# A change to a kernel

A Trainium2 kernel in raw Bass. Each change is traced through the code before it is run; then its result is given, and at the end why.

## The inputs

From the reference program:

~~~python
kernel_name = 'mk_xattn_seq_d2_seqx_r4_0fff61'
~~~

The reference program's inputs, by name, type and shape:

~~~text
x: float32 [16, 256, 512]
ctx_2048: float32 [16, 256, 512]
L0_xattn_w_q: float32 [512, 512]
L0_xattn_w_k: float32 [512, 512]
L0_xattn_w_v: float32 [512, 512]
L0_xattn_w_o: float32 [512, 512]
L0_xattn_alpha: float32 []
L1_xattn_theta_w: float32 [128, 256]
L1_xattn_theta_b: float32 [128]
L1_xattn_phi_w: float32 [128, 256]
L1_xattn_phi_b: float32 [128]
L1_xattn_g_w: float32 [128, 256]
L1_xattn_g_b: float32 [128]
L1_xattn_w_w: float32 [256, 128]
L1_xattn_w_b: float32 [256]
L1_xattn_bn_gamma: float32 [256]
L1_xattn_bn_beta: float32 [256]
L1_xattn_bn_mean: float32 [256]
L1_xattn_bn_var: float32 [256]
~~~

## The kernel

This version passes the check below. Parts that the changes do not touch are left out, as marked.

~~~python
from contextlib import ExitStack
import numpy as np
import concourse.bass as bass
from concourse import mybir
from concourse.alu_op_type import AluOpType as ALU
ACT = mybir.ActivationFunctionType
AX = mybir.AxisListType
F32 = mybir.dt.float32
F32R = mybir.dt.float32r
P = 128
B, L, S, H = 16, 256, 256, 512
CI = 128
PAIRS = B // 2
KH, KL, KS = H // P, L // P, S // P
EPS = 1e-5
IDLE_PRODUCTS = 8
SQUARE = 32
BLOCKS = P // SQUARE
SCALE = float(H) ** -0.5
W_B, GAMMA, BETA, MEAN, VAR, THETA_B, PHI_B, G_B, N_COL = 0, 2, 4, 6, 8, 10, 11, 12, 13
ROW_PHI_B, ROW_GAMMA, ROW_VAR, ROW_ALPHA, N_ROW = 0, CI, CI + L, CI + 2 * L, CI + 2 * L + 1
def two_stage_cross_attention(nc, x, x_t, ctx_n, ctx_t, w_q, w_k, w_v, w_o_t, g_w, phi_n, phi_w_t, theta_w_t,
                              w_w_t, cols, rows, out):
    with ExitStack() as stack:
        def sb(name, shape, dt=F32):
            return stack.enter_context(nc.sbuf_tensor(name, shape, dt))
        def split(name, shape):
            return sb(name + "_hi", shape, F32R), sb(name + "_lo", shape, F32R)
        def sem(name):
            return stack.enter_context(nc.semaphore(name))
# ... lines 31 to 46 left out
        moved = nc.dram_tensor("moved", [2, BLOCKS, BLOCKS, SQUARE, KL * KS * SQUARE], F32).ap()
        gram_moved = nc.dram_tensor("gram_moved", [2, BLOCKS, BLOCKS, SQUARE, KS * KS * SQUARE], F32).ap()
        phi_moved = nc.dram_tensor("phi_moved", [BLOCKS, BLOCKS, SQUARE, 2 * KS * SQUARE], F32).ap()
        u = split("u", [P, 2 * KS, CI])
        t1 = split("t1", [P, 2, L])
        theta = split("theta", [P, 2, H])
        qk = split("qk", [P, KH, H])
        ov = split("ov", [P, KH, H])
        phi_w = split("phi_w", [P, KS, CI])
        theta_w = split("theta_w", [P, KL, CI])
        wg_sides = sb("wg_sides", [P, KS, 2, L], F32R)
        wg = wg_sides[:, :, 0], wg_sides[:, :, 1]
        g_bias = sb("g_bias", [P, CI])
        wg_bias = sb("wg_bias", [P, L])
        gram_raw = sb("gram_raw", [P, 2, KS, S])
        gram = split("gram", [P, KS, 2, S])
        phi_rows = sb("phi_rows", [P, S])
        sum_sides = sb("sum_sides", [P, KS, 2, 2], F32R)
        col = sb("col", [P, N_COL])
        row = sb("row", [P, N_ROW])
        std_col = sb("std_col", [P, KL])
        bn_col = sb("bn_col", [P, KL])
# ... lines 69 to 77 left out
        sums_moved = nc.dram_tensor("sums_moved", [2, P, KS], F32).ap()
        sum_rows = row[:, ROW_GAMMA:ROW_GAMMA + 2 * S].rearrange("p (b s) -> p b s", b=2)
        pT_raw = probs[:].rearrange("p b t (q a) -> p b (t q) a", a=P).rearrange(
            "p b q (x a) -> p b q x a", a=SQUARE)
        setup_raw = blocks[:].rearrange("p b j x a -> p (b j x a)")
        phi_raw = setup_raw[:, 0:KS * CI].rearrange("p (k n) -> p k n", k=KS)
        theta_raw = setup_raw[:, KS * CI:KS * CI + KL * CI].rearrange("p (k n) -> p k n", k=KL)
        setup_rows = probs[:].rearrange("p b t s -> p (b t s)")
        std_row, bn_row = setup_rows[:, 0:L], setup_rows[:, L:2 * L]
        t1_raw = blocks[:, 0].rearrange("p j x a -> p (j x a)").rearrange("p (b l) -> p b l", b=2)
        late_raw = phi_blocks[:].rearrange("p j x a -> p (j x a)")
        g_raw, ww_raw = late_raw[:, 0:S], late_raw[:, S:S + L]
        early_u = [t[:].rearrange("p x n -> p (x n)") for t in u]
        g_parts = [t[:, 0:S] for t in early_u]
        g_bias_parts = [t[:, S:S + CI] for t in early_u]
        ww_parts = [t[:, 0] for t in t1]
        def by_k(t):
            return t.rearrange("p a k n -> p (a k) n")
        def as_k(t):
            return t.rearrange("p b k l -> p (b k l)").rearrange("p (k n) -> p k n", k=KH)
        wk_raw, wq_raw = by_k(xb[:]), as_k(cT_raw[:])
        wv_raw, wo_raw = as_k(xT_raw[:]), by_k(c_raw[:])
        t_flat = t_sides[:].rearrange("p k b h s -> p (k b h s)")
        wk = [t_flat[:, n * KH * H:(n + 1) * KH * H].rearrange("p (k n) -> p k n", k=KH) for n in range(2)]
# ... lines 102 to 104 left out
        banks = stack.enter_context(nc.psum_tensor("bank", [P, 8, 512], F32))
        bank = [banks[:, n] for n in range(8)]
        SCORE_BANK = [slice(0, 2), slice(4, 6)]
        VO_BANK = [[2, 3], [6, 7]]
        PHI_BANK, FIRST_PHI_BANK, FIRST_V_BANK = 2, 6, 7
        DELTA_BANK = [[2, 3], [4, 5]]
        TT_BANK = [2, 4, 0, 7]
        THETA_BANK = [3, 5]
        T1_BANK = slice(4, 6)
        OUT_BANK = [[1, 6], [4, 5]]
        GRAM_BANK = [[0, 1], [6, 7]]
        WG_BANK, WG_BIAS_BANK = 3, 2
        FIRST_T1_BANK = slice(6, 8)
        LAST_T1_BANK = [slice(4, 5), 2]
        LAST_THETA_BANK = [0, 1]
        LAST_OUT_BANK = [[6, 7], slice(4, 6), slice(2, 4)]
        OV_ORDER = [2, 3, 0, 1]
        WEIGHT_HALF = [slice(0, H // 2), slice(H // 2, H)]
        w_loaded = [None] + [sem(f"w_loaded{n}") for n in range(1, 2 * KH)]
        first_lhs_loaded = [sem(f"first_lhs_loaded{n}") for n in range(2)]
        first_rhs_loaded = [sem(f"first_rhs_loaded{n}") for n in range(2)]
        first_rhs_hi = sem("first_w_rhs_hi")
        params_loaded = sem("params_loaded")
        small_w_loaded = sem("small_w_loaded")
# ... lines 129 to 136 left out
        cT_hi, cT_lo = sem("cT_hi_made"), sem("cT_lo_made")
        c_summed = sem("c_summed")
        phi_rows_loaded = sem("phi_rows_loaded")
        sums_stored, sums_loaded = sem("c_sums_stored"), sem("c_sums_loaded")
        sums_weighted = sem("c_sums_weighted")
        sums_hi, sums_lo = sem("c_sums_hi_made"), sem("c_sums_lo_made")
        first_v_done, first_v_opened = sem("first_v_done"), sem("first_v_opened")
        var_made, std_made = sem("var_made"), sem("std_made")
        bn_step, ww_scaled = sem("bn_step"), sem("ww_scaled")
        ones_made = sem("ones_made")
        g_bias_made = sem("g_bias_made")
        wg_factor_hi, wg_factor_lo = sem("wg_factor_hi_made"), sem("wg_factor_lo_made")
        wg_done, wg_hi, wg_lo = sem("wg_done"), sem("wg_hi_made"), sem("wg_lo_made")
        wg_bias_made = sem("wg_bias_made")
        qk_done, qk_hi, qk_lo = sem("qk_done"), sem("qk_hi_made"), sem("qk_lo_made")
        ov_done, ov_hi, ov_lo = sem("ov_done"), sem("ov_hi_made"), sem("ov_lo_made")
        tT_done, tT_hi, tT_lo = sem("tT_done"), sem("tT_hi_made"), sem("tT_lo_made")
        gram_done, cross_copied = sem("gram_done"), sem("gram_cross_copied")
        corner_added, gram_read = sem("gram_corner_added"), sem("gram_read")
        gram_blocks_made = sem("gram_blocks_made")
# ... lines 157 to 179 left out
        def counts(eng, p, per_pair, offsets):
            return {n: per_pair * p + n if isinstance(p, int) else eng.snap(per_pair * p + n) for n in offsets}
        block = stack.enter_context(nc.Block())
        @block.sync
        def _(sp):
            def load_chunk(n, pairs):
                for dst, src, k in pairs:
                    sp.dma_start(dst[:, k, :], src[k * P:(k + 1) * P, :]).then_inc(w_loaded[n], 16)
            def load_xT(p):
                sp.dma_start(xT_raw[:], x_t[p]).then_inc(xT_loaded, 16)
            def load_cT(p):
                sp.dma_start(cT_raw[:], ctx_t[p]).then_inc(cT_loaded, 16)
            def load_c(p):
                sp.dma_start(c_raw[:], ctx_n[p]).then_inc(c_loaded, 16)
            def load_x(p, b):
                sp.dma_start(xb[:, b], x[p, :, b]).then_inc(x_loaded[b], 16)
            def store(p, b):
                sp.dma_start(out[p, :, b], xb[:, b]).then_inc(stored[b], 16)
            def send(scratch, squares, done):
                sp.dma_start(scratch.rearrange("j q i n -> (q i) j n"),
                             squares.rearrange("p j x a -> p j (x a)")).then_inc(done, 16)
            def fetch(dst, scratch, landed):
                for j in range(BLOCKS):
                    sp.dma_start(dst[j * SQUARE:(j + 1) * SQUARE].rearrange("p q x a -> p q (x a)"),
                                 scratch[j].rearrange("q i n -> i q n")).then_inc(landed, 16)
# ... lines 205 to 208 left out
            for k in range(2, KH):
                load_chunk(k, [(wk_raw, w_k, k), (wq_raw, w_q, k)])
            sp.dma_start(col[:], cols).then_inc(params_loaded, 16)
            sp.dma_start(row[:], rows.partition_broadcast(P)).then_inc(params_loaded, 16)
            for k in range(KH):
                load_chunk(KH + k, [(wv_raw, w_v, k), (wo_raw, w_o_t, k)])
            sp.dma_start(phi_raw, phi_w_t.rearrange("(k p) n -> p k n", p=P)).then_inc(small_w_loaded, 16)
            sp.dma_start(theta_raw, theta_w_t.rearrange("(k p) n -> p k n", p=P)).then_inc(small_w_loaded, 16)
            sp.dma_start(ww_raw, w_w_t).then_inc(small_w_loaded, 16)
# ... lines 218 to 241 left out
                def fetch_phi():
                    sp.wait_ge(phi_stored, turned[16])
                    fetch(phi_blocks[:], phi_moved, phi_loaded)
                def next_x(b):
                    sp.wait_ge(stored[b], 16 * p)
                    load_x(p, b)
                def send_squares(b):
                    sp.wait_ge(blocks_made, two[b + 1])
                    send(moved[b], blocks[:, b], blocks_stored[b])
                def fetch_squares(b):
                    sp.wait_ge(blocks_stored[b], turned[16])
                    fetch(pT_raw[:, b], moved[b], pT_loaded[b])
# ... lines 254 to 311 left out
        def _(pe):
            def product(dst, lhsT, rhs, k_tiles):
                for k in range(k_tiles):
                    (ahi, alo), (bhi, blo) = lhsT(k), rhs(k)
                    pe.matmul(dst, ahi, bhi, start=(k == 0), stop=False)
                    pe.matmul(dst, ahi, blo, start=False, stop=False)
                    mm = pe.matmul(dst, alo, bhi, start=False, stop=(k == k_tiles - 1))
                return mm
            def cut(parts, *at):
                return tuple(t[at] for t in parts)
            every = slice(None)
            def tile(n):
                return slice(n * P, (n + 1) * P)
            for _ in range(IDLE_PRODUCTS):
                pe.matmul(bank[7][:], nc.const_aps.tensor(1.0, (P, P), mybir.dt.bfloat16),
                          nc.const_aps.tensor(1.0, (P, H), mybir.dt.bfloat16), start=True, stop=True)
            def first_high_products():
                for n, at in enumerate(WEIGHT_HALF):
                    pe.wait_ge(first_rhs_hi, n + 1)
                    for m in range(KH):
                        if n == 0 and m % 2 == 0:
                            pe.wait_ge(lhs_hi, 1 + m // 2)
                        pe.matmul(bank[m][:, at], wk[0][:, 0, tile(m)], wq[0][:, 0, at], start=(n == 0), stop=False)
            for n, (lhs, rhs, done) in enumerate(((wk, wq, qk_done), (wv, wo, ov_done))):
                for k in range(KH):
                    for a, b in ((0, 0), (0, 1), (1, 0)):
# ... lines 338 to 345 left out
                        for m in range(KH):
                            mm = pe.matmul(bank[KH * n + m][:], lhs[a][:, k, tile(m)], rhs[b][:, k, :],
                                           start=(k == 0 and a == b), stop=(k == KH - 1 and a == 1))
                            if k == KH - 1 and a == 1:
                                mm.then_inc(done, 1)
            def t_tile(m):
                product(bank[TT_BANK[m]][:].rearrange("p (b s) -> p b s", b=2), lambda k: cut(qk, every, k, tile(m)),
                        lambda k: cut(cT, every, k),
                        KH).then_inc(tT_done, 1)
            def high_scores(b, at_k, stop=False):
                for lt in range(KL):
                    for k in at_k:
                        mm = pe.matmul(banks[:, SCORE_BANK[b]][:, lt], xT[0][:, b, k, tile(lt)],
                                       t_sides[:, k, b].rearrange("p h s -> p (h s)"),
                                       start=(k == 0), stop=(stop and k == KH - 1))
                return mm
            def low_scores(b, stop=False):
                for lt in range(KL):
                    for k in range(KH):
                        mm = pe.matmul(banks[:, SCORE_BANK[b]][:, lt, 0:S], xT[1][:, b, k, tile(lt)], tT[0][:, k, b],
                                       start=False, stop=(stop and k == KH - 1))
                return mm
            def values(b, st):
                product(bank[VO_BANK[b][st]][:], lambda k: cut(cT, every, k, b, tile(st)),
                        lambda k: cut(ov, every, k, every), KH).then_inc(vo_done, 1)
            def gram_rows(b, i):
                for k in range(KH):
                    mm = pe.matmul(bank[GRAM_BANK[b][i]][:, i * P:], cT[0][:, k, b, tile(i)],
                                   c_sides[:, k, b].rearrange("p h s -> p (h s)")[:, i * P:],
                                   start=(k == 0), stop=(k == KH - 1))
                mm.then_inc(gram_done, 1)
            def phi_gram(to_bank):
                product(bank[to_bank][:].rearrange("p (b s) -> p b s", b=2), lambda k: cut(phi_w, every, k, every),
                        lambda k: cut(gram, every, k), KS).then_inc(phi_done, 1)
            def first_v():
                pe.wait_ge(sums_lo, 1)
                for k in range(KS):
                    pe.matmul(bank[FIRST_V_BANK][:, 0:4], phi_w[0][:, k], sum_sides[:, k].rearrange("p h b -> p (h b)"),
                              start=(k == 0), stop=False)
                for k in range(KS):
                    mm = pe.matmul(bank[FIRST_V_BANK][:, 0:2], phi_w[1][:, k], sum_sides[:, k, 0], start=False,
                                   stop=(k == KS - 1))
                mm.then_inc(first_v_done, 1)
            def w_g_bias():
                for k in range(KS):
                    product(bank[WG_BANK][:, k * L:(k + 1) * L], lambda _: cut(g_parts, every, tile(k)),
                            lambda _: ww_parts, 1)
                product(bank[WG_BIAS_BANK][:, 0:L], lambda _: g_bias_parts, lambda _: ww_parts, 1).then_inc(wg_done, 1)
            def delta(b, lt):
                product(bank[DELTA_BANK[b][lt]][:], lambda k: cut(pT, every, b, lt * KS + k, every),
                        lambda k: cut(vo, every, b, k, every), KS).then_inc(delta_done, 1)
            def w_g_phi(batches, t1_banks):
                for n, b in enumerate(batches):
                    for k in range(KS):
                        pe.matmul(banks[:, t1_banks][:, n], u[0][:, 2 * b + k],
                                  wg_sides[:, k].rearrange("p h l -> p (h l)"), start=(k == 0), stop=False)
                for n, b in enumerate(batches):
                    for k in range(KS):
                        mm = pe.matmul(banks[:, t1_banks][:, n, 0:L], u[1][:, 2 * b + k], wg[0][:, k],
                                       start=False, stop=(k == KS - 1))
                    mm.then_inc(t1_done, 1)
            def last_w_g_phi():
                product(bank[LAST_T1_BANK[1]][:, 0:L], lambda k: cut(u, every, 2 + k, every),
                        lambda k: cut(wg, every, k, every), KS).then_inc(t1_done, 1)
            def theta_product(dst, b, at, rows_split):
                def x1_row(k):
                    pe.wait_ge(x1_lo, rows_split[k])
                    return cut(x1, every, b, k, at)
                product(dst, lambda k: cut(theta_w, every, k, every), x1_row, KL).then_inc(theta_done, 1)
            def theta_rows(b, rows_split):
                theta_product(bank[THETA_BANK[b]][:], b, every, rows_split)
            def output(b, ct, banks=OUT_BANK):
                product(bank[banks[b][ct]][:], lambda k: cut(t1, every, b, tile(ct)),
                        lambda k: cut(theta, every, b, every), 1).then_inc(out_done, 1)
            def last_theta(half, rows_split):
                theta_product(bank[LAST_THETA_BANK[half]][:, 0:L], 1, slice(half * L, (half + 1) * L), rows_split)
            def last_output(half, ct):
                at = slice(half * L, (half + 1) * L)
                product(banks[:, LAST_OUT_BANK[1 + half]][:, ct, 0:L], lambda k: cut(t1, every, 1, tile(ct)),
                        lambda k: cut(theta, every, 1, at), 1).then_inc(out_done, 1)
            def both_rows(b):
                for i in range(KS):
                    gram_rows(b, i)
# ... lines 429 to 431 left out
            t_tile(0)
            pe.wait_ge(ov_lo, 2)
            both_rows(1)
            pe.wait_ge(ov_lo, KH)
            t_tile(1)
            pe.wait_ge(gram_read, 1)
            t_tile(2)
            pe.wait_ge(gram_read, 2)
            t_tile(3)
            pe.wait_ge(wg_factor_lo, 3)
            pe.wait_ge(tT_lo, 2)
            w_g_bias()
            def pair(p, first=False, last=False):
                two, four = counts(pe, p, 2, [1, 2, 3, 4]), counts(pe, p, 4, [-2, 0, 1, 2, 3, 4, 5, 6])
                pe.wait_ge(tT_lo, four[3])
                pe.wait_ge(xT_lo, two[2])
                if not first:
                    pe.wait_ge(out_made, four[-2])
                high_scores(0, range(KH - 1))
                pe.wait_ge(tT_lo, four[4])
                high_scores(0, [KH - 1])
# ... lines 453 to 455 left out
                low_scores(0, stop=True).then_inc(scores_done, 1)
                low_scores(1)
                high_scores(1, range(1, KH), stop=True).then_inc(scores_done, 1)
                if first:
                    pe.wait_ge(small_lo, 2)
                    pe.wait_ge(gram_lo, 2)
                    phi_gram(FIRST_PHI_BANK)
                    first_v()
                    pe.wait_ge(wg_lo, 1)
                    pe.wait_ge(wg_bias_made, 1)
                else:
                    pe.wait_ge(phi_turned, p + 1)
                for st in range(KS):
                    values(0, st)
                if first:
                    pe.wait_ge(phi_turned, p + 1)
                    pe.wait_ge(v_made, 2)
                else:
                    pe.wait_ge(scores_summed, two[2])
# ... lines 475 to 546 left out
        def _(act):
            def hi(dst, src, made, **more):
                act.activation(dst, src, ACT.Identity, **more).then_inc(made, 1)
            for n, at in enumerate(WEIGHT_HALF):
# ... lines 551 to 559 left out
            def cT_parts(count):
                act.wait_ge(cT_loaded, count)
                for half in range(2):
                    hi(cT[0][:, 2 * half:2 * half + 2], cT_raw[:, 2 * half:2 * half + 2], cT_hi)
            def xT_part(b, count):
                act.wait_ge(xT_loaded, count)
                hi(xT[0][:, b], xT_raw[:, b], xT_hi)
            def c_sums(count):
                act.wait_ge(c_loaded, count)
                for b in range(2):
                    for k in range(KS):
                        act.activation(c_raw[:, b, k], c_raw[:, b, k], ACT.Identity,
                                       accum_out=c_sum[:, b * KS + k:b * KS + k + 1]).then_inc(c_summed, 1)
            def send_sums(count):
                act.wait_ge(c_summed, count)
                act.dma_start(sums_moved.rearrange("b p k -> p b k"),
                              c_sum[:].rearrange("p (b k) -> p b k", b=2)).then_inc(sums_stored, 16)
            def fetch_sums(count):
                act.wait_ge(sums_stored, count)
                act.dma_start(row[:, ROW_GAMMA:ROW_GAMMA + 2 * S],
                              sums_moved.rearrange("b p k -> (b p k)").partition_broadcast(P)).then_inc(sums_loaded, 16)
            def tT_part(m, count):
                act.wait_ge(tT_done, count)
                hi(tT[0][:, m], bank[TT_BANK[m]][:].rearrange("p (b s) -> p b s", b=2), tT_hi)
            def cross_copy(b, i, count):
                act.wait_ge(gram_done, count)
                hi(gram_raw[:, b, i], bank[GRAM_BANK[b][i]][:, S:2 * S], cross_copied)
# ... lines 587 to 589 left out
            cT_parts(16)
            act.wait_ge(small_w_loaded, 64)
            hi(phi_w[0][:], phi_raw, small_hi)
            hi(theta_w[0][:], theta_raw, small_hi)
            hi(g_parts[0], g_raw, wg_factor_hi)
            act.wait_ge(var_made, 2)
            act.activation(std_row, bn_row, ACT.Sqrt).then_inc(std_made, 1)
            act.activation(std_col[:], bn_col[:], ACT.Sqrt).then_inc(std_made, 1)
            act.wait_ge(ov_done, KH)
# ... lines 599 to 604 left out
                xT_part(b, 16)
            for i in range(KS):
                cross_copy(1, i, KS + i + 1)
            c_sums(16)
            act.wait_ge(c_summed, 4)
            hi(sum_sides[:, :, 0], c_sum[:].rearrange("p (b k) -> p k b", b=2), sums_hi)
            tT_part(1, 2)
            act.wait_ge(ww_scaled, 1)
            hi(ww_parts[0], ww_raw, wg_factor_hi)
            act.wait_ge(g_bias_made, 1)
            hi(g_bias_parts[0], g_bias[:], wg_factor_hi)
            for m in range(2, KH):
                tT_part(m, m + 1)
            def gram_part(b, count, pairs_read=None):
                act.wait_ge(gram_made, count)
                if pairs_read is not None:
                    act.wait_ge(phi_done, pairs_read)
                hi(gram[0][:, :, b], gram_raw[:, b], gram_hi)
            act.activation(neg_max[:, 0], std_col[:], ACT.Exp)
            for b in range(2):
                gram_part(b, KS * (b + 1))
            def pair(p, first=False, last=False):
# ... lines 627 to 629 left out
                def low_scores(b):
                    act.wait_ge(scores_done, two[b + 1])
                    if not first:
                        act.wait_ge(pT_lo, two[-1 + b])
                    hi(probs[:, b], banks[:, SCORE_BANK[b], S:2 * S], low_scores_copied)
                def exp(b):
                    act.wait_ge(neg_max_made, two[b + 1])
                    for lt in range(KL):
                        e = act.activation(probs[:, b, lt], probs[:, b, lt], ACT.Exp,
                                           bias=neg_max[:, b, lt:lt + 1], scale=SCALE,
                                           accum_out=row_sum[:, b, lt:lt + 1])
                    e.then_inc(probs_made, 1)
                def vo_part(b, st):
                    if not first:
                        act.wait_ge(delta_done, four[-2 + 2 * b])
                    act.wait_ge(vo_done, four[2 * b + st + 1])
                    hi(vo[0][:, b, st], bank[VO_BANK[b][st]][:], vo_hi)
                def pT_part(b):
                    act.wait_ge(pT_loaded[b], landed[16 * BLOCKS])
                    if not first:
                        act.wait_ge(delta_done, four[2 * b - 2])
                    hi(pT[0][:, b].rearrange("p x (q a) -> p x q a", q=BLOCKS),
                       pT_raw[:, b].rearrange("p q x a -> p x q a"), pT_hi)
                def x1_part(b, lt):
                    if lt == 0 and not first:
                        act.wait_ge(theta_done, two[-1 + b])
                    act.wait_ge(x1_made, four[2 * b + lt + 1])
                    hi(x1[0][:, b, lt], xb[:, b, lt], x1_hi)
                def u_part():
                    act.wait_ge(u_made, four[4])
                    if not first:
                        act.wait_ge(t1_done, two[0])
                    hi(u[0][:].rearrange("p x (q a) -> p x q a", q=BLOCKS),
                       phi_blocks[:].rearrange("p q x a -> p x q a"), u_hi)
                def v_sums():
                    act.wait_ge(sums_weighted, two[0])
                    for b in range(2):
                        act.activation(sum_rows[:, b], sum_rows[:, b], ACT.Identity, bias=phi_bias[:],
                                       accum_out=v[:, b:b + 1]).then_inc(v_made, 1)
                def t1_part(b):
                    act.wait_ge(t1_made, two[b + 1])
                    hi(t1[0][:, b], t1_raw[:, b], t1_hi)
                def theta_part(b):
                    act.wait_ge(theta_done, two[b + 1])
                    if not first:
                        act.wait_ge(out_done, four[2 * b - 2])
                    hi(theta[0][:, b], bank[THETA_BANK[b]][:], theta_hi, bias=col[:, THETA_B:THETA_B + 1])
                def add_out_bias(b, lt):
                    act.wait_ge(x1_lo, four[2 * b + lt + 1])
                    hi(xb[:, b, lt], xb[:, b, lt], bias_added, bias=out_bias[:, lt:lt + 1])
# ... lines 680 to 700 left out
                    act.dma_start(out[p, :, 0, 1], xb[:, 0, 1]).then_inc(tile_stored, 16)
                    act.wait_ge(out_made, four[4])
                    act.dma_start(out[p, :, 1, 0, L:H], xb[:, 1, 0, L:H]).then_inc(tile_stored, 16)
                low_scores(0)
                if not first:
                    v_sums()
                if first:
                    act.wait_ge(wg_done, 1)
                    hi(wg[0][:], bank[WG_BANK][:].rearrange("p (k l) -> p k l", k=KS), wg_hi)
                    hi(wg_bias[:], bank[WG_BIAS_BANK][:, 0:L], wg_bias_made)
                exp(0)
                low_scores(1)
                if not first:
                    u_part()
                exp(1)
                vo_part(0, 0)
                if first:
                    xT_part(0, loads[32])
                vo_part(0, 1)
# ... lines 720 to 758 left out
                    xT_part(1, loads[32])
                theta_part(1)
                if not first:
                    act.wait_ge(v_made, two[2])
                    fetch_sums(loads[16])
                for b in range(2):
                    gram_part(b, four[4 + KS * (b + 1)], pairs_done[1])
                if first:
                    act.wait_ge(bn_step, 9)
                    fetch_sums(loads[16])
                tT_part(2, four[7])
                tT_part(3, four[8])
            pair(0, first=True)
            with act.Fori(1, PAIRS - 1) as p:
                pair(p)
            pair(PAIRS - 1, last=True)
        @block.vector
        def _(dve):
            def lo(parts, hi_made, count, at, src, made):
                dve.wait_ge(hi_made, count)
                dve.tensor_tensor(parts[1][at], src, parts[0][at].bitcast(F32), ALU.subtract).then_inc(made, 1)
# ... lines 780 to 793 left out
            def cT_part(half, reached):
                at = (every, slice(2 * half, 2 * half + 2))
                lo(cT, cT_hi, reached, at, cT_raw[at], cT_lo)
            def xT_part(b, count):
                lo(xT, xT_hi, count, (every, b), xT_raw[:, b], xT_lo)
            def tT_part(m, count):
                lo(tT, tT_hi, count, (every, m), bank[TT_BANK[m]][:].rearrange("p (b s) -> p b s", b=2), tT_lo)
            def gram_squares(b, copied, corner):
                upper, lower = (bank[n][:] for n in GRAM_BANK[b])
                dve.wait_ge(cross_copied, copied[0])
                dve.tensor_tensor(gram_raw[:, b, 0, P:S], upper[:, P:S], gram_raw[:, b, 0, P:S],
                                  ALU.add).then_inc(corner_added, 1)
                dve.wait_ge(cross_copied, copied[1])
                dve.wait_ge(corner_added, corner)
                for i in range(KS):
                    t = dve.transpose(
                        gram_blocks[:, b, :, i * KS:(i + 1) * KS].rearrange("p j k a -> p k j a"),
                        gram_raw[:, b, i].rearrange("p (k j i) -> p k j i", k=KS, i=SQUARE))
                t.then_inc(gram_blocks_made, 1)
                dve.wait_ge(gram_blocks_made, corner)
                dve.tensor_tensor(gram_raw[:, b, 0, 0:P], upper[:, 0:P], gram_raw[:, b, 0, 0:P], ALU.add)
                dve.tensor_tensor(gram_raw[:, b, 1, P:S], lower[:, P:S], gram_raw[:, b, 1, P:S],
                                  ALU.add).then_inc(gram_read, 1)
            dve.wait_ge(params_loaded, 32)
            dve.tensor_scalar(bn_row, row[:, ROW_VAR:ROW_VAR + L], EPS, None, ALU.add).then_inc(var_made, 1)
            dve.tensor_scalar(bn_col[:], col[:, VAR:VAR + KL], EPS, None, ALU.add).then_inc(var_made, 1)
            for m in range(KH):
                lo(qk, qk_hi, m + 1, (every, m), bank[m][:], qk_lo)
            for half in range(2):
                cT_part(half, half + 1)
            lo(phi_w, small_hi, 1, (every,), phi_raw, small_lo)
            lo(theta_w, small_hi, 2, (every,), theta_raw, small_lo)
            dve.wait_ge(ones_made, 1)
            dve.tensor_scalar(g_bias[:], g_bias[:], col[:, G_B:G_B + 1], None, ALU.mult).then_inc(g_bias_made, 1)
            dve.tensor_scalar(phi_bias[:], col[:, PHI_B:PHI_B + 1], float(H) / S, None, ALU.mult).then_inc(bn_step, 1)
            dve.tensor_scalar(phi_h[:], col[:, PHI_B:PHI_B + 1], float(H), None, ALU.mult).then_inc(bn_step, 1)
            dve.wait_ge(std_made, 2)
            dve.reciprocal(bn_row, std_row).then_inc(bn_step, 1)
            dve.reciprocal(bn_col[:], std_col[:]).then_inc(bn_step, 1)
            for n, m in enumerate(OV_ORDER):
                dve.wait_ge(ov_hi, n + 1)
                dve.scalar_tensor_tensor(out=ov[1][:, m, :], in0=bank[KH + m][:], scalar=row[:, ROW_ALPHA:ROW_ALPHA + 1],
                                         in1=ov[0][:, m, :].bitcast(F32), op0=ALU.mult,
                                         op1=ALU.subtract).then_inc(ov_lo, 1)
            gram_squares(0, [1, 2], 1)
            tT_part(0, 1)
            for b in range(2):
                xT_part(b, b + 1)
            gram_squares(1, [3, 4], 2)
            tT_part(1, 2)
            dve.wait_ge(bn_step, 4)
            dve.scalar_tensor_tensor(out=bn_row, in0=bn_row, scalar=1.0 / H, in1=row[:, ROW_GAMMA:ROW_GAMMA + L],
                                     op0=ALU.mult, op1=ALU.mult).then_inc(bn_step, 1)
            dve.tensor_tensor(bn_col[:], bn_col[:], col[:, GAMMA:GAMMA + KL], ALU.mult).then_inc(bn_step, 1)
            dve.tensor_tensor(out_bias[:], col[:, W_B:W_B + KL], col[:, MEAN:MEAN + KL], ALU.subtract).then_inc(bn_step, 1)
            dve.wait_ge(bn_step, 7)
            dve.tensor_tensor(ww_raw, ww_raw, bn_row, ALU.mult).then_inc(ww_scaled, 1)
            dve.tensor_tensor(out_bias[:], out_bias[:], bn_col[:], ALU.mult).then_inc(bn_step, 1)
            dve.wait_ge(bn_step, 8)
            dve.tensor_tensor(out_bias[:], out_bias[:], col[:, BETA:BETA + KL], ALU.add).then_inc(bn_step, 1)
            dve.wait_ge(bn_step, 9)
            dve.wait_ge(sums_hi, 1)
            dve.tensor_tensor(sum_sides[:, :, 1], c_sum[:].rearrange("p (b k) -> p k b", b=2),
                              sum_sides[:, :, 0].bitcast(F32), ALU.subtract).then_inc(sums_lo, 1)
            lo(g_parts, wg_factor_hi, 1, every, g_raw, wg_factor_lo)
            lo(ww_parts, wg_factor_hi, 2, every, ww_raw, wg_factor_lo)
            dve.wait_ge(g_bias_made, 1)
            lo(g_bias_parts, wg_factor_hi, 3, every, g_bias[:], wg_factor_lo)
            for m in range(2, KH):
                tT_part(m, m + 1)
            def gram_close(b, landed, read):
                dve.wait_ge(gram_loaded[b], landed)
                dve.wait_ge(gram_read, read)
                turned = gram_blocks[:, b].rearrange("p q (i k) a -> p k i q a", i=KS)
                for k in range(KS):
                    whole = gram_raw[:, b, k].rearrange("p (i q a) -> p i q a", i=KS, q=BLOCKS)
                    dve.tensor_tensor(whole, whole, turned[:, k], ALU.add).then_inc(gram_made, 1)
            def gram_part(b, count):
                lo(gram, gram_hi, count, (every, every, b), gram_raw[:, b], gram_lo)
            dve.wait_ge(phi_rows_loaded, 16)
            def weigh_sums(landed):
                dve.wait_ge(sums_loaded, landed)
                for b in range(2):
                    dve.tensor_tensor(sum_rows[:, b], sum_rows[:, b], phi_rows[:], ALU.mult).then_inc(sums_weighted, 1)
            for b in range(2):
                gram_close(b, 16 * BLOCKS, b + 1)
                gram_part(b, b + 1)
            def pair(p, first=False, last=False):
# ... lines 882 to 885 left out
                def row_maxima(b):
                    dve.wait_ge(low_scores_copied, two[b + 1])
                    dve.tensor_tensor(probs[:, b], banks[:, SCORE_BANK[b], 0:S], probs[:, b],
                                      ALU.add).then_inc(scores_summed, 1)
                    dve.wait_ge(scores_summed, two[b + 1])
                    dve.tensor_reduce(row_max[:, b], probs[:, b], AX.X, ALU.max).then_inc(max_made, 1)
                    dve.wait_ge(max_made, two[b + 1])
                    dve.tensor_scalar(neg_max[:, b], row_max[:, b], -SCALE, None, ALU.mult).then_inc(neg_max_made, 1)
                def turn_squares(b):
                    dve.wait_ge(probs_made, two[b + 1])
                    if not first:
                        dve.wait_ge(blocks_stored[b], loads[0])
                    dve.transpose(blocks[:, b].rearrange("p j x a -> p x j a"),
                                  probs[:, b].rearrange("p t (k j i) -> p (t k) j i", k=KS, i=SQUARE)
                                  ).then_inc(blocks_made, 1)
                def invert_sums(b):
                    dve.wait_ge(probs_made, two[b + 1])
                    dve.reciprocal(inv_sum[:, b], row_sum[:, b]).then_inc(inv_sum_made, 1)
                def vo_part(b, st):
                    lo(vo, vo_hi, four[2 * b + st + 1], (every, b, st), bank[VO_BANK[b][st]][:], vo_lo)
                def pT_part(b):
                    dve.wait_ge(pT_hi, two[b + 1])
                    dve.tensor_tensor(pT[1][:, b].rearrange("p x (q a) -> p x q a", q=BLOCKS),
                                      pT_raw[:, b].rearrange("p q x a -> p x q a"),
                                      pT[0][:, b].rearrange("p x (q a) -> p x q a", q=BLOCKS).bitcast(F32),
                                      ALU.subtract).then_inc(pT_lo, 1)
                def phi_squares(count, from_bank):
                    dve.wait_ge(phi_done, count)
                    dve.transpose(phi_blocks[:].rearrange("p j x a -> p x j a"),
                                  bank[from_bank][:].rearrange("p (x j i) -> p x j i", x=2 * KS, i=SQUARE)
                                  ).then_inc(phi_turned, 1)
                def u_rows():
                    dve.wait_ge(phi_loaded, landed[16 * BLOCKS])
                    phi_b = row[:, ROW_PHI_B:ROW_PHI_B + CI].rearrange("p (q a) -> p q a", q=BLOCKS)
                    for b in range(2):
                        for k in range(KS):
                            at = phi_blocks[:, :, b * KS + k]
                            dve.scalar_tensor_tensor(out=at, in0=phi_b, scalar=c_sum[:, b * KS + k:b * KS + k + 1], in1=at,
                                                     op0=ALU.mult, op1=ALU.add).then_inc(u_made, 1)
                def u_part():
                    dve.wait_ge(u_hi, p + 1)
                    dve.tensor_tensor(u[1][:].rearrange("p x (q a) -> p x q a", q=BLOCKS),
                                      phi_blocks[:].rearrange("p q x a -> p x q a"),
                                      u[0][:].rearrange("p x (q a) -> p x q a", q=BLOCKS).bitcast(F32),
                                      ALU.subtract).then_inc(u_lo, 1)
                def x1_row(b, lt):
                    if lt == 0:
                        dve.wait_ge(x_loaded[b], loads[16])
                        dve.wait_ge(inv_sum_made, two[b + 1])
                    dve.wait_ge(delta_done, four[2 * b + lt + 1])
                    dve.scalar_tensor_tensor(out=xb[:, b, lt], in0=bank[DELTA_BANK[b][lt]][:],
                                             scalar=inv_sum[:, b, lt:lt + 1], in1=xb[:, b, lt],
                                             op0=ALU.mult, op1=ALU.add).then_inc(x1_made, 1)
                def x1_rows(b):
                    for lt in range(KL):
                        x1_row(b, lt)
                def x1_part(b, lt):
                    lo(x1, x1_hi, four[2 * b + lt + 1], (every, b, lt), xb[:, b, lt], x1_lo)
                def t1_rows(batches, t1_banks):
                    for n, b in enumerate(batches):
                        dve.wait_ge(t1_done, two[b + 1])
                        dve.wait_ge(v_made, two[b + 1])
                        dve.scalar_tensor_tensor(out=t1_raw[:, b], in0=wg_bias[:], scalar=v[:, b:b + 1],
                                                 in1=banks[:, t1_banks][:, n, 0:L], op0=ALU.mult,
                                                 op1=ALU.add).then_inc(t1_opened, 1)
                    at = slice(batches[0], batches[-1] + 1)
                    dve.wait_ge(t1_opened, two[batches[-1] + 1])
                    dve.tensor_tensor(t1_raw[:, at], banks[:, t1_banks, L:2 * L], t1_raw[:, at],
                                      ALU.add).then_inc(t1_made, len(batches))
                def last_t1_rows():
                    dve.wait_ge(t1_done, two[2])
                    dve.wait_ge(v_made, two[2])
                    dve.scalar_tensor_tensor(out=t1_raw[:, 1], in0=wg_bias[:], scalar=v[:, 1:2],
                                             in1=bank[LAST_T1_BANK[1]][:, 0:L], op0=ALU.mult,
                                             op1=ALU.add).then_inc(t1_made, 1)
                def t1_part(b):
                    lo(t1, t1_hi, two[b + 1], (every, b), t1_raw[:, b], t1_lo)
                def theta_part(b):
                    dve.wait_ge(theta_hi, two[b + 1])
                    dve.scalar_tensor_tensor(out=theta[1][:, b], in0=bank[THETA_BANK[b]][:],
                                             scalar=col[:, THETA_B:THETA_B + 1], in1=theta[0][:, b].bitcast(F32),
                                             op0=ALU.add, op1=ALU.subtract).then_inc(theta_lo, 1)
                def out_rows(b, ct):
                    dve.wait_ge(out_done, four[2 * b + ct + 1])
                    dve.scalar_tensor_tensor(out=xb[:, b, ct], in0=bank[OUT_BANK[b][ct]][:],
                                             scalar=out_bias[:, ct:ct + 1], in1=xb[:, b, ct],
                                             op0=ALU.add, op1=ALU.add).then_inc(out_made, 1)
                def close_last():
# ... lines 974 to 998 left out
                    for ct in range(KL):
                        dve.wait_ge(bias_added, 1 + ct)
                        dve.wait_ge(out_done, four[1 + ct])
                        dve.tensor_tensor(xb[:, 0, ct], bank[LAST_OUT_BANK[0][ct]][:], xb[:, 0, ct],
                                          ALU.add).then_inc(out_made, 1)
                    dve.wait_ge(bias_added, 2 * KL)
                    for half, at in enumerate(halves):
                        dve.wait_ge(out_done, four[4 + 2 * half])
                        dve.tensor_tensor(xb[:, 1, :, at], banks[:, LAST_OUT_BANK[1 + half], 0:L], xb[:, 1, :, at],
                                          ALU.add).then_inc(out_made, 1)
                if not first:
                    weigh_sums(loads[0])
# ... lines 1011 to 1017 left out
                if first:
                    phi_squares(1, FIRST_PHI_BANK)
                    dve.wait_ge(first_v_done, 1)
                    dve.tensor_scalar(v[:], bank[FIRST_V_BANK][:, 0:2], phi_h[:], None, ALU.add).then_inc(first_v_opened, 1)
                    dve.wait_ge(first_v_opened, 1)
                    dve.tensor_tensor(v[:], bank[FIRST_V_BANK][:, 2:4], v[:], ALU.add).then_inc(v_made, 2)
                else:
                    u_part()
# ... lines 1026 to 1047 left out
                vo_part(1, 1)
                if first:
                    u_rows()
                for half in range(2):
                    cT_part(half, two[3 + half])
                    if first and half == 0:
                        u_part()
                x1_rows(0)
                if first:
                    dve.wait_ge(wg_bias_made, 1)
                    t1_rows([0, 1], FIRST_T1_BANK)
                for lt in range(KL):
                    x1_part(0, lt)
                if first:
                    t1_part(0)
                    t1_part(1)
                x1_rows(1)
                gram_squares(0, [four[5], four[7]], two[3])
                gram_squares(1, [four[6], four[8]], two[4])
# ... lines 1067 to 1084 left out
                phi_squares(pairs_done[2], PHI_BANK)
                out_rows(1, 0)
                out_rows(1, 1)
            pair(0, first=True)
            with dve.Fori(1, PAIRS - 1) as p:
                pair(p)
            pair(PAIRS - 1, last=True)
        @block.gpsimd
        def _(pool):
            pool.memset(g_bias[:], 1.0).then_inc(ones_made, 1)
def kernel(**inputs):
    import concourse.bacc as bacc
    from concourse.bass_utils import run_bass_kernel_spmd
    a = {n: np.asarray(v) for n, v in inputs.items()}
    def pairs(t, rows_of):
        t = t.reshape(PAIRS, 2, rows_of, P, t.shape[-1])
        return t.transpose(0, 3, 1, 2, 4)
    x, ctx = a["x"], a["ctx_2048"]
    l1 = "L1_xattn_"
    per_channel = [a[l1 + n].reshape(KL, P).T for n in ("w_b", "bn_gamma", "bn_beta", "bn_mean", "bn_var")]
    arrays = {
        "x": pairs(x, KL),
        "x_t": pairs(x.transpose(0, 2, 1), KH),
        "ctx_n": pairs(ctx, KS),
        "ctx_t": pairs(ctx.transpose(0, 2, 1), KH).transpose(0, 1, 3, 2, 4),
        "w_q": a["L0_xattn_w_q"],
        "w_k": a["L0_xattn_w_k"],
        "w_v": a["L0_xattn_w_v"],
        "w_o_t": a["L0_xattn_w_o"].T,
        "g_w": a[l1 + "g_w"],
        "phi_n": a[l1 + "phi_w"].reshape(CI, KS, P).transpose(0, 2, 1).reshape(CI, S),
        "phi_w_t": a[l1 + "phi_w"].T,
        "theta_w_t": a[l1 + "theta_w"].T,
        "w_w_t": a[l1 + "w_w"].T,
        "cols": np.concatenate(per_channel + [a[l1 + n].reshape(CI, 1) for n in ("theta_b", "phi_b", "g_b")],
                               axis=1),
        "rows": np.concatenate([a[l1 + "phi_b"], a[l1 + "bn_gamma"], a[l1 + "bn_var"],
                                a["L0_xattn_alpha"].reshape(1)]),
    }
    arrays = {n: np.ascontiguousarray(v) for n, v in arrays.items()}
    nc = bacc.Bacc("TRN2", target_bir_lowering=False, num_devices=1)
    args = {n: nc.dram_tensor(n, v.shape, F32, kind="ExternalInput").ap() for n, v in arrays.items()}
    out = nc.dram_tensor("out", (PAIRS, P, 2, KL, H), F32, kind="ExternalOutput").ap()
    two_stage_cross_attention(nc, out=out, **args)
    got = run_bass_kernel_spmd(nc, [arrays], core_ids=[0]).results[0]["out"]
    return got.transpose(0, 2, 3, 1, 4).reshape(B, L, H)
~~~

## The check

Each version is built for the chip and then run in the instruction-level simulator with its race detector on. The run must end, and the outputs must be finite and agree with the reference within bounds. A version can fail by a data race, a semaphore race, a deadlock, NaN or inf, wrong values, a read of memory that it has not written, or a refusal by the build. The simulator fills memory that was never written with NaN and refuses most reads of bytes that still belong to an earlier tile.

## Change 1, to the kernel above

~~~diff
--- before.py
+++ after.py
@@ -1091,7 +1091,11 @@
             pair(PAIRS - 1, last=True)
         @block.gpsimd
         def _(pool):
-            pool.memset(g_bias[:], 1.0).then_inc(ones_made, 1)
+            pool.wait_ge(small_w_loaded, 64)
+            pool.wait_ge(params_loaded, 32)
+            pool.tensor_scalar(wg_bias[:], ww_raw, col[:, G_B:G_B + 1], None, ALU.mult).then_inc(ones_made, 1)
+            pool.wait_ge(ones_made, 1)
+            pool.partition_all_reduce(wg_bias[:], wg_bias[:], P, bass.bass_isa.ReduceOp.add).then_inc(ones_made, 1)
 def kernel(**inputs):
     import concourse.bacc as bacc
     from concourse.bass_utils import run_bass_kernel_spmd
~~~

### Trace

1. Single hunk, in the gpsimd block.
 - Removed: `pool.memset(g_bias[:], 1.0).then_inc(ones_made, 1)`, which touches `g_bias` [128, 128] and `ones_made`.
 - Added: waits on `small_w_loaded` at 64 and `params_loaded` at 32.
 - Added: a `tensor_scalar` from `ww_raw` and `col[:, G_B:G_B + 1]` into `wg_bias` [128, 256], incrementing `ones_made`.
 - Added: a wait on `ones_made` at 1.
 - Added: an in-place `partition_all_reduce` on `wg_bias`, incrementing `ones_made` again.

2. Can the new waits be met? `params_loaded` gets 16 from `col` and 16 from `row`, so 32. `small_w_loaded` shows three increments (phi, theta, ww), and ACT already waits for 64 on it before `hi(phi_w[0][:], phi_raw, small_hi)`. The fourth load falls in left-out lines, and 64 is the full count. Both waits close, and neither load depends on the pool.

3. Are the new operands legal? `ww_raw` is `late_raw[:, S:S + L]`, [128, 256] F32 in SBUF. `col` is an SBUF [P, 1] scalar, and `wg_bias` is SBUF F32. No PSUM is touched, which matters because the Trainium skill says GpSimd cannot reach PSUM. Cross-partition reduction is GpSimd's work. The Trainium skill does not say how the builder checks the `P` argument or the reduce op, so a refusal by the build is not established.

4. Are the two pool instructions ordered with each other? The all-reduce reads partitions that other Q7 cores wrote. The Trainium skill warns that consecutive Pool instructions are no barrier between the cores and asks for a semaphore wait. `pool.wait_ge(ones_made, 1)` is that wait, on the first instruction's completion. Closed.

5. Can the pool's read of `ww_raw` meet a DVE rewrite? DVE runs `dve.tensor_tensor(ww_raw, ww_raw, bn_row, ALU.mult)` much later in its stream than `dve.wait_ge(ones_made, 1)`. The first `ones_made` increment comes on completion of the `tensor_scalar`, so the read is finished by then. `late_raw` also aliases `phi_blocks`, whose later writers follow on DVE or on DMA waits downstream of it. Closed.

6. Is `ones_made` ambiguous? The values are 1 and then 2. The second increment is issued only after the pool itself saw 1, so every wait at 1 is met by the first increment. No semaphore race.

7. What does DVE read once it passes `ones_made`? The next instruction is `dve.tensor_scalar(g_bias[:], g_bias[:], col[:, G_B:G_B + 1], None, ALU.mult).then_inc(g_bias_made, 1)`. Its `in0` is `g_bias`, all 128 by 128 values. Which instruction wrote those bytes?
 - `g_bias = sb("g_bias", [P, CI])` is an allocation of its own, not a view of another buffer.
 - Its printed uses are this in-place multiply, `hi(g_bias_parts[0], g_bias[:], wg_factor_hi)` and `lo(g_bias_parts, ..., g_bias[:], wg_factor_lo)`. The last two only read it, after the multiply.
 - The removed memset was the only printed producer of the ones, and the replacement writes `wg_bias`, a different tensor.
 
 The semaphore is therefore satisfied while the data it used to announce does not exist. The read finds memory that was never written, on every schedule.

8. Where would the values go? NaN fill times `col` gives NaN in `g_bias`. ACT and DVE split it into `g_bias_parts`. `w_g_bias` multiplies these into `WG_BIAS_BANK`, and `hi(wg_bias[:], bank[WG_BIAS_BANK][:, 0:L], wg_bias_made)` copies the product into `wg_bias`. `t1_rows` then uses that for every pair, so non-finite outputs would follow if the run went on.

9. Does the new reduction have a consumer? Nothing printed waits on `ones_made` at 2. ACT's `hi(wg_bias[:], ...)` waits only on `wg_done`, and that chain passes through `ones_made` at 1. So the pool's all-reduce on `wg_bias` and ACT's write of the same bytes are unordered: a possible data race. ACT's write happens in pair 0, after `w_g_bias`, and so later than the DVE multiply of step 7. The PE products that would fill `WG_BIAS_BANK` depend on that multiply through `g_bias_made`.

10. Left-out lines are assumed not to write `g_bias`. `close_last` and the rest of `pair` play no part at this setup point.

11. Weighing: two faults stand. The unordered `wg_bias` accesses need the later ACT write, reached only through `g_bias_made`. The DVE multiply of an uninitialised `g_bias` is certain and sits upstream of that write; NaN downstream is its consequence. The forecast is a failure by reading never-written memory, with NaN or the race report as the less likely first symptoms.

Verdict before the run: it reads memory that it has not written, or goes out of bounds (chance of passing: 3 in 100).

### Result

The version read memory that it had not written, or went out of bounds.

~~~text
RuntimeError: Attempt to read data for sbuf tensor g_bias (id: 39) accessed memory that's uninitialized
~~~

## Trying a fix

Step 7 found this: sbuf tensor `g_bias` (id 39) is read by DVE's multiply with no writer. The repair retires the `g_bias` route, feeds the reduction `ww_raw` after `ww_scaled`, and makes it the sole writer of `wg_bias`, which also closes step 9's race.

~~~diff
--- before.py
+++ after.py
@@ -389,7 +389,7 @@
             def w_g_bias():
                 for k in range(KS):
-                    product(bank[WG_BANK][:, k * L:(k + 1) * L], lambda _: cut(g_parts, every, tile(k)),
-                            lambda _: ww_parts, 1)
-                product(bank[WG_BIAS_BANK][:, 0:L], lambda _: g_bias_parts, lambda _: ww_parts, 1).then_inc(wg_done, 1)
+                    mm = product(bank[WG_BANK][:, k * L:(k + 1) * L], lambda _: cut(g_parts, every, tile(k)),
+                                 lambda _: ww_parts, 1)
+                mm.then_inc(wg_done, 1)
             def delta(b, lt):
                 product(bank[DELTA_BANK[b][lt]][:], lambda k: cut(pT, every, b, lt * KS + k, every),
@@ -439,5 +439,5 @@
             pe.wait_ge(gram_read, 2)
             t_tile(3)
-            pe.wait_ge(wg_factor_lo, 3)
+            pe.wait_ge(wg_factor_lo, 2)
             pe.wait_ge(tT_lo, 2)
             w_g_bias()
@@ -612,6 +612,4 @@
             act.wait_ge(ww_scaled, 1)
             hi(ww_parts[0], ww_raw, wg_factor_hi)
-            act.wait_ge(g_bias_made, 1)
-            hi(g_bias_parts[0], g_bias[:], wg_factor_hi)
             for m in range(2, KH):
                 tT_part(m, m + 1)
@@ -708,5 +706,4 @@
                     act.wait_ge(wg_done, 1)
                     hi(wg[0][:], bank[WG_BANK][:].rearrange("p (k l) -> p k l", k=KS), wg_hi)
-                    hi(wg_bias[:], bank[WG_BIAS_BANK][:, 0:L], wg_bias_made)
                 exp(0)
                 low_scores(1)
@@ -824,6 +821,4 @@
             lo(phi_w, small_hi, 1, (every,), phi_raw, small_lo)
             lo(theta_w, small_hi, 2, (every,), theta_raw, small_lo)
-            dve.wait_ge(ones_made, 1)
-            dve.tensor_scalar(g_bias[:], g_bias[:], col[:, G_B:G_B + 1], None, ALU.mult).then_inc(g_bias_made, 1)
             dve.tensor_scalar(phi_bias[:], col[:, PHI_B:PHI_B + 1], float(H) / S, None, ALU.mult).then_inc(bn_step, 1)
             dve.tensor_scalar(phi_h[:], col[:, PHI_B:PHI_B + 1], float(H), None, ALU.mult).then_inc(bn_step, 1)
@@ -858,6 +853,4 @@
             lo(g_parts, wg_factor_hi, 1, every, g_raw, wg_factor_lo)
             lo(ww_parts, wg_factor_hi, 2, every, ww_raw, wg_factor_lo)
-            dve.wait_ge(g_bias_made, 1)
-            lo(g_bias_parts, wg_factor_hi, 3, every, g_bias[:], wg_factor_lo)
             for m in range(2, KH):
                 tT_part(m, m + 1)
@@ -1017,4 +1010,5 @@
                 row_maxima(1)
                 if first:
+                    dve.wait_ge(ones_made, 1)
                     phi_squares(1, FIRST_PHI_BANK)
                     dve.wait_ge(first_v_done, 1)
@@ -1094,7 +1088,8 @@
             pool.wait_ge(small_w_loaded, 64)
             pool.wait_ge(params_loaded, 32)
+            pool.wait_ge(ww_scaled, 1)
             pool.tensor_scalar(wg_bias[:], ww_raw, col[:, G_B:G_B + 1], None, ALU.mult).then_inc(ones_made, 1)
             pool.wait_ge(ones_made, 1)
-            pool.partition_all_reduce(wg_bias[:], wg_bias[:], P, bass.bass_isa.ReduceOp.add).then_inc(ones_made, 1)
+            pool.partition_all_reduce(wg_bias[:], wg_bias[:], P, bass.bass_isa.ReduceOp.add).then_inc(wg_bias_made, 1)
 def kernel(**inputs):
     import concourse.bacc as bacc
~~~

No printed line reads `g_bias` any more. The pool multiplies scaled weights, and `wg_bias_made` announces the reduced sum to PE and DVE. The factor count falls from 3 to 2. DVE waits on `ones_made` before the transpose overwrites `ww_raw`, and its early wait is gone, so `ww_scaled` closes no cycle. The risks are left-out waits on the retired counts and the in-place all-reduce, perhaps not yet executed; both seem moderate. Chance of passing: 77 in 100.

The patched version passed the check.

The run confirms that the `g_bias` read is gone and that the in-place `partition_all_reduce` builds and gives values within bounds; the patched version was not run on a chip. The patch cures the fault. The reduction is not alone in writing `wg_bias`: the pool's `tensor_scalar` writes it first, and the two are its only printed writers. The pool now starts behind `ww_scaled`, because in this patch the bias is summed from the scaled weights. On the printed lines `pe.wait_ge(wg_bias_made, 1)` could go, since no bias product fills `WG_BIAS_BANK`. `g_bias` and `g_bias_parts` stay unused. No hunk was tested alone.

## Why change 1 failed

The deciding rule, that memory must be written before it is read, comes from the check. A semaphore says that the instruction carrying its increment has completed, not that a given tensor is filled. Before the change the memset filled the tensor and carried that increment itself, so DVE's wait covered both.

A chip would be harmed, by the code: the bias would be built from leftover bytes instead of ones. Not run on a chip.

The trace in hindsight. The forecast was right. Step 7 decided it, by asking who writes `g_bias` once the memset is gone. Step 2's fourth load of `small_w_loaded` rests on left-out lines (three printed increments make 48), and step 10 assumes no unseen write of `g_bias`, which fits the message. The pass settles step 3's doubt for the builder: the same `partition_all_reduce` call, but for the semaphore it increments, builds in the patched version. Step 9's second fault was likely but not shown, since the read came first; the patched version lacks it, having removed ACT's write and put the waits on `wg_bias_made` behind the reduction. Step 8's NaN path was not run. The trace missed that change 1's pool multiply read `ww_raw` before `bn_row` scaled it, so its sum would have been the wrong bias had anything used it; the patch's wait on `ww_scaled` mends that.

To carry over. When a change moves a semaphore increment from one producer to another, check what the instructions behind each wait on it read: those bytes must still have a writer ordered before the read. A tensor whose initializer was removed needs either another such writer or no readers left.
